# A change to a kernel

A Trainium2 kernel in Tile. Each change is traced through the code before it is run; then its result is given, and at the end why.

## The inputs

From the reference program:

~~~python
kernel_name = 'mk_adj_preln_d1_adj_512_0e1a82'
def setup_inputs(seed: int = 0):
    np.random.seed(seed)
    _w = jnp.asarray
    def _rec_inputs():
        import jax
        import jax.numpy as jnp
        _gk = jax.random.key(seed)
        x = -1.394e-06 + 0.9999 * jax.random.normal(jax.random.fold_in(_gk, 1), (32, 512, 512), jnp.float32)
        _a = jax.random.bernoulli(jax.random.fold_in(_gk, 2), 0.0078125, (32, 512, 512))
        _a = jnp.logical_or(_a, jnp.swapaxes(_a, -1, -2))
        _a = jnp.logical_or(_a, jnp.eye(512, dtype=bool))
        adj = _a.astype(jnp.int32)
        return x, adj
    x, adj = _rec_inputs()
    def _L0_gnn_setup():
        import jax, jax.numpy as jnp
        import numpy as np
        NEG_INF = -1000000000.0
        NEG_SLOPE = 0.2
        def gat_layer(x, mask, W, a_src, a_dst, bias, concat):
            B, N, _ = x.shape
            H, F = a_src.shape
            xl = (x @ W).reshape(B, N, H, F)
            asrc = jnp.einsum('bnhf,hf->bnh', xl, a_src)
            adst = jnp.einsum('bnhf,hf->bnh', xl, a_dst)
            e = jax.nn.leaky_relu(asrc[:, :, None, :] + adst[:, None, :, :], NEG_SLOPE)
            e = jnp.where(mask[..., None], e, NEG_INF)
            attn = jax.nn.softmax(e, axis=1)
            out = jnp.einsum('bsdh,bshf->bdhf', attn, xl)
            if concat:
                out = out.reshape(B, N, H * F)
            else:
                out = out.mean(axis=2)
            return out + bias
        key = jax.random.key(seed)
        ks = jax.random.split(key, 10)
        B, N, Din, Fh, H, Dout = (8, 1024, 512, 256, 4, 512)
        s = 0.05
        return {'adj': jax.random.randint(ks[0], (B, N, N), 0, 2, dtype=jnp.int32), 'x': jax.random.normal(ks[1], (B, N, Din), dtype=jnp.float32), 'W1': jax.random.normal(ks[2], (Din, H * Fh), dtype=jnp.float32) * s, 'att_src1': jax.random.normal(ks[3], (H, Fh), dtype=jnp.float32) * s, 'att_dst1': jax.random.normal(ks[4], (H, Fh), dtype=jnp.float32) * s, 'b1': jax.random.normal(ks[5], (H * Fh,), dtype=jnp.float32) * s, 'W2': jax.random.normal(ks[6], (H * Fh, Dout), dtype=jnp.float32) * s, 'att_src2': jax.random.normal(ks[7], (1, Dout), dtype=jnp.float32) * s, 'att_dst2': jax.random.normal(ks[8], (1, Dout), dtype=jnp.float32) * s, 'b2': jax.random.normal(ks[9], (Dout,), dtype=jnp.float32) * s}
    _L0_gnn_all = _L0_gnn_setup()
    _L0_gnn_in = {k: v for k, v in _L0_gnn_all.items() if k in ('W1', 'att_src1', 'att_dst1', 'b1', 'W2', 'att_src2', 'att_dst2', 'b2', )}
    del _L0_gnn_all
    return {
        "x": x,
        "adj": adj,
        "L0_gnn_W1": _L0_gnn_in["W1"],
        "L0_gnn_att_src1": _L0_gnn_in["att_src1"],
        "L0_gnn_att_dst1": _L0_gnn_in["att_dst1"],
        "L0_gnn_b1": _L0_gnn_in["b1"],
        "L0_gnn_W2": _L0_gnn_in["W2"],
        "L0_gnn_att_src2": _L0_gnn_in["att_src2"],
        "L0_gnn_att_dst2": _L0_gnn_in["att_dst2"],
        "L0_gnn_b2": _L0_gnn_in["b2"],
    }
~~~

## The kernel

This version passes the check below.

~~~python
from contextlib import ExitStack
import concourse.bass as bass
import concourse.tile as tile
from concourse import mybir
from concourse._compat import with_exitstack
from concourse.masks import make_identity
F32 = mybir.dt.float32
BF16 = mybir.dt.bfloat16
I32 = mybir.dt.int32
AF = mybir.ActivationFunctionType
OP = mybir.AluOpType
PSUM = bass.MemoryType.PSUM
DRAM = bass.MemoryType.DRAM
P = 128
EPS = 1e-5
SLOPE = 0.2
BIG = 2.0**100
def rows_of(ap, n):
    return bass.AP(tensor=ap.tensor, offset=ap.offset, ap=[[0, n], [1, ap.shape[-1]]])
@with_exitstack
def tile_gat(
    ctx: ExitStack,
    tc: tile.TileContext,
    x: bass.AP,
    adj: bass.AP,
    w1: bass.AP,
    as1: bass.AP,
    ad1: bass.AP,
    b1: bass.AP,
    w2: bass.AP,
    as2: bass.AP,
    ad2: bass.AP,
    b2: bass.AP,
    out: bass.AP,
):
    nc = tc.nc
    B, N, D = x.shape
    H, FH = as1.shape
    HF = H * FH
    DO = w2.shape[1]
    NT = N // P
    KT = D // P
    FT = HF // P
    FPH = FH // P
    W = FH + 2
    assert N == 512 and D == 512 and DO == D and FH == 256 and H == 4
    const = ctx.enter_context(tc.tile_pool(name="const", bufs=1))
    work = ctx.enter_context(tc.tile_pool(name="work", bufs=2))
    psum = ctx.enter_context(tc.tile_pool(name="psum", bufs=1, space=PSUM))
    dram = ctx.enter_context(tc.tile_pool(name="dram", bufs=2, space=DRAM))
    nc.scalar.preload_act_table_set("natural_log_exp_and_others")
    identf = const.tile([P, P], F32, name="identf")
    make_identity(nc, identf)
    identb = const.tile([P, P], BF16, name="identb")
    nc.vector.tensor_copy(identb, identf)
    diag = const.tile([P, P], BF16, name="diag")
    nc.vector.tensor_scalar_mul(diag, identf, BIG)
    half = const.tile([P, NT], F32, name="half")
    nc.vector.memset(half, -0.5)
    w1_sb = const.tile([P, KT, H, W], F32, name="w1_sb")
    KH = FT // 2
    W2H = DO // 2 + 1
    w2_sb = const.tile([P, 7, KH, W2H], F32, name="w2_sb")
    b1_sb = const.tile([P, FT], F32, name="b1_sb")
    b2_sb = const.tile([P, DO], F32, name="b2_sb")
    xl = const.tile([P, NT, H, W], F32, name="xl")
    xl2 = const.tile([P, NT, DO + 2], F32, name="xl2")
    def weights1():
        for k in range(KT):
            nc.sync.dma_start(
                w1_sb[:, k, :, 2:], w1[k * P : (k + 1) * P, :].rearrange("p (h f) -> p h f", h=H)
            )
        for h in range(H):
            for a, v in enumerate((as1, ad1)):
                bc = work.tile([P, FH], F32, tag="l", name=f"a1_{a}_{h}", bufs=3)
                nc.sync.dma_start(bc, rows_of(v[h], P))
                for k in range(KT):
                    junk = work.tile([P, FH], F32, tag="et", name=f"j1_{a}_{h}_{k}", bufs=2)
                    nc.vector.scalar_tensor_tensor(
                        junk, w1_sb[:, k, h, 2:], 1.0, bc, op0=OP.mult, op1=OP.mult,
                        accum_out=w1_sb[:, k, h, a : a + 1],
                    )
    def weights2():
        b11, b21, b22, b12 = (w2_sb[:, i] for i in (0, 1, 2, 6))
        at = {(0, 0): b11, (0, 1): b12, (1, 0): b21, (1, 1): b22}
        for (r, c), t in at.items():
            nc.sync.dma_start(
                t[:, :, 1 - c : W2H - c],
                w2[r * HF // 2 : (r + 1) * HF // 2, c * DO // 2 : (c + 1) * DO // 2].rearrange(
                    "(k p) f -> p k f", p=P
                ),
            )
        nc.sync.dma_start(b1_sb, b1.rearrange("(c p) -> p c", p=P))
        nc.sync.dma_start(b2_sb, rows_of(b2, P))
        part = const.tile([P, 2, FT, 2], F32, name="part")
        for a, v in enumerate((as2, ad2)):
            bc = work.tile([P, DO], F32, tag="l", name=f"a2_{a}", bufs=3)
            nc.sync.dma_start(bc, rows_of(v[0], P))
            for (r, c), t in at.items():
                for k in range(KH):
                    junk = work.tile([P, DO], F32, tag="et", name=f"j2_{a}_{r}_{c}_{k}", bufs=2)
                    nc.vector.scalar_tensor_tensor(
                        junk[:, : DO // 2], t[:, k, 1 - c : W2H - c], 1.0,
                        bc[:, c * DO // 2 : (c + 1) * DO // 2], op0=OP.mult, op1=OP.mult,
                        accum_out=part[:, a, r * KH + k, c : c + 1],
                    )
        for a in range(2):
            for r in range(2):
                g = part[:, a, r * KH : (r + 1) * KH, :]
                col = slice(0, 1) if a == 0 else slice(W2H - 1, W2H)
                nc.vector.tensor_add(at[r, a][:, :, col], g[:, :, 0:1], g[:, :, 1:2])
        t4, t1, t2, t3 = (w2_sb[:, i] for i in (3, 4, 5, 6))
        nc.vector.tensor_sub(t1, b12, b11)
        nc.vector.tensor_sub(t2, b22, t1)
        nc.vector.tensor_sub(t3, b22, b12)
        nc.vector.tensor_sub(t4, b21, t2)
    XT, ADJ, HT, MASK, MASKT = {}, {}, {}, {}, {}
    def load(b):
        XT[b] = []
        for t in range(NT):
            xt = work.tile([P, D], F32, tag="x", name=f"x{b}_{t}", bufs=4)
            nc.sync.dma_start(xt, x[b, t * P : (t + 1) * P, :])
            XT[b].append(xt)
    def load_adj(b):
        ADJ[b] = []
        for t in range(NT):
            a = work.tile([P, N], I32, tag="adj", name=f"adj{b}_{t}", bufs=2)
            nc.sync.dma_start(a, adj[b, t * P : (t + 1) * P, :])
            ADJ[b].append(a)
    def norm(b):
        stats = work.tile([P, NT, nc.vector.BN_STATS_DIM], F32, tag="stats", name=f"stats{b}")
        mv = work.tile([P, NT, nc.vector.BN_AGGR_DIM], F32, tag="mv", name=f"mv{b}")
        for t in range(NT):
            nc.vector.bn_stats(stats[:, t, :], XT[b][t])
            nc.vector.bn_aggr(mv[:, t, :], stats[:, t, :])
        rstd = work.tile([P, NT], F32, tag="rstd", name=f"rstd{b}")
        nc.vector.tensor_scalar_add(rstd, mv[:, :, 1], EPS)
        nc.gpsimd.tensor_tensor(rstd, rstd, half, op=OP.pow)
        yield
        HT[b] = work.tile([P, KT, N], F32, tag="ht", name=f"ht{b}", bufs=1)
        for t in range(NT):
            hn = XT[b][t]
            nc.vector.tensor_scalar(
                hn, hn, mv[:, t, 0:1], rstd[:, t : t + 1], op0=OP.subtract, op1=OP.mult
            )
            ps = psum.tile([P, KT, P], F32, tag="tp", name=f"pht{b}_{t}", bufs=2)
            for k in range(KT):
                nc.tensor.transpose(ps[:, k, :], hn[:, k * P : (k + 1) * P], identf)
            nc.scalar.activation(HT[b][:, :, t * P : (t + 1) * P], ps, AF.Relu)
            yield
        del XT[b]
    def masks(b):
        m = work.tile([P, NT, N], BF16, tag="m", name=f"m{b}", bufs=3)
        for t, a in enumerate(ADJ.pop(b)):
            nc.vector.tensor_scalar(m[:, t, :], a, 0.0, BIG, op0=OP.is_gt, op1=OP.mult)
        blocks = bass.AP(tensor=m.tensor, offset=m.offset, ap=[m.ap[0], [N + P, NT], [1, P]])
        nc.vector.tensor_max(blocks, blocks, diag[:, None, :].to_broadcast([P, NT, P]))
        MASK[b] = m
    def turned_masks(b):
        m = MASK[b]
        MASKT[b] = work.tile([P, NT, N], BF16, tag="mt", name=f"mt{b}", bufs=2)
        for d in range(NT):
            ps = psum.tile([P, N], BF16, tag="tp", name=f"pm{b}_{d}", bufs=2)
            for t in range(NT):
                nc.tensor.transpose(
                    ps[:, t * P : (t + 1) * P], m[:, t, d * P : (d + 1) * P], identb
                )
            nc.vector.tensor_scalar_add(MASKT[b][:, d, :], ps, -BIG)
            yield
    class Soft:
        def __init__(self, b, layer, cols, give):
            self.b, self.layer, self.cols_of, self.give = b, layer, cols, give
            self.g = 2 if layer == 1 else 1
            self.sc, self.lo, self.asr, self.r, self.rr, self.p = {}, {}, {}, {}, {}, {}
        def spread(self, v, rows, tag, more):
            name = f"{self.b}_{self.layer}_{more}"
            k = rows * NT
            ps = psum.tile([k, P], F32, tag="tp", name=f"p{tag}{name}", bufs=2)
            nc.tensor.transpose(ps, v, identf)
            sb = work.tile([k, P], F32, tag=f"r{tag}{k}", name=f"r{tag}{name}")
            nc.vector.tensor_copy(sb, ps)
            dr = dram.tile([k, P], F32, tag=f"d{tag}{k}", name=f"d{tag}{name}")
            nc.sync.dma_start(dr, sb)
            o = work.tile([P, 2, N], F32, tag=f"o{tag}", name=f"o{tag}{name}", bufs=2)
            nc.sync.dma_start(
                o[:, :rows].rearrange("p r n -> p (r n)"),
                bass.AP(tensor=dr.tensor, offset=dr.offset, ap=[[0, P], [1, rows * N]]),
            )
            return o
        def columns(self, i):
            n, lay = self.g, self.layer
            sc = work.tile([P, 2, n, NT], F32, tag=f"sc{lay}", name=f"sc{self.b}_{lay}_{i}", bufs=3)
            self.cols_of(sc, i)
            lo = work.tile([P, 2, n, NT], F32, tag=f"lo{lay}", name=f"lo{self.b}_{lay}_{i}", bufs=3)
            nc.vector.tensor_scalar_mul(lo[:, 0], sc[:, 0], 1.0 - SLOPE)
            nc.vector.tensor_scalar_mul(lo[:, 1], sc[:, 0], SLOPE)
            self.sc[i], self.lo[i] = sc, lo
        def rows(self, i):
            self.asr[i] = self.spread(
                self.sc[i][:, 0].rearrange("p h t -> p (h t)"), self.g, "as", i
            )
        def first(self, h):
            i, j = divmod(h, self.g)
            name = f"{self.b}_{self.layer}_{h}"
            ad = self.sc[i][:, 1, j, :]
            low = work.tile([P, NT], F32, tag="low", name=f"low{name}")
            tot = work.tile([P, NT], F32, tag="tot", name=f"tot{name}")
            for d in range(NT):
                e = work.tile([P, N], F32, tag="l", name=f"l{name}_{d}", bufs=3)
                nc.vector.tensor_scalar(e, self.asr[i][:, j, :], ad[:, d : d + 1], None, op0=OP.add)
                nc.vector.scalar_tensor_tensor(e, e, SLOPE, e, op0=OP.mult, op1=OP.max)
                nc.vector.tensor_tensor_reduce(
                    out=e, in0=e, in1=MASKT[self.b][:, d, :], scale=-1.0, scalar=BIG,
                    op0=OP.add, op1=OP.min, accum_out=low[:, d : d + 1],
                )
                nc.scalar.activation(
                    e, e, AF.Exp, bias=low[:, d : d + 1], scale=-1.0, accum_out=tot[:, d : d + 1]
                )
            nc.scalar.activation(tot, tot, AF.Ln)
            nc.vector.tensor_sub(low, low, tot)
            r = work.tile([P, 2, NT], F32, tag="r", name=f"r{name}")
            nc.vector.tensor_add(r[:, 0, :], ad, low)
            nc.vector.scalar_tensor_tensor(
                r[:, 1, :], ad, SLOPE, low, op0=OP.mult, op1=OP.add
            )
            self.r[h] = r
        def turn(self, h):
            self.rr[h] = self.spread(self.r.pop(h).rearrange("p i t -> p (i t)"), 2, "rr", h)
        def second(self, h):
            i, j = divmod(h, self.g)
            p = work.tile([P, NT, N], F32, tag="p", name=f"p{self.b}_{self.layer}_{h}", bufs=3)
            rr = self.rr.pop(h)
            lo = self.lo[i]
            for t in range(0, NT, 2):
                for u in (t, t + 1):
                    nc.vector.scalar_tensor_tensor(
                        p[:, u, :], rr[:, 0, :], lo[:, 0, j, u : u + 1], rr[:, 1, :],
                        op0=OP.add, op1=OP.max,
                    )
                    nc.scalar.activation(
                        p[:, u, :], p[:, u, :], AF.Exp, bias=lo[:, 1, j, u : u + 1]
                    )
                pp = p[:, t : t + 2, :]
                nc.vector.tensor_tensor(pp, pp, MASK[self.b][:, t : t + 2, :], op=OP.min)
            self.give(h, p)
    PS1, PS2, H1, LEFT = {}, {}, {}, {}
    def project1(b):
        ht = HT.pop(b)
        for hp in (0, 2):
            for t in range(NT):
                for h in (hp, hp + 1):
                    ps = psum.tile([P, 512], F32, tag="mm", name=f"pxl{b}_{t}_{h}", bufs=6)
                    for k in range(KT):
                        nc.tensor.matmul(
                            ps[:, :W], ht[:, k, t * P : (t + 1) * P], w1_sb[:, k, h, :],
                            start=(k == 0), stop=(k == KT - 1),
                        )
                    nc.scalar.activation(xl[:, t, h, :], ps[:, :W], AF.Copy)
                yield
    def cols1(sc, i):
        nc.vector.tensor_copy(
            sc, xl[:, :, 2 * i : 2 * i + 2, 0:2].rearrange("p t h c -> p c h t")
        )
    def gather1(b):
        H1[b] = work.tile([P, FT, N], F32, tag="h1", name=f"h1{b}", bufs=1)
        for h in range(H):
            p = PS1.pop((b, h))
            for f in range(FPH):
                g = h * FPH + f
                ps = psum.tile([P, 512], F32, tag="mm", name=f"po{b}_{g}", bufs=6)
                for s in range(NT):
                    nc.tensor.matmul(
                        ps, xl[:, s, h, 2 + f * P : 2 + (f + 1) * P], p[:, s, :],
                        start=(s == 0), stop=(s == NT - 1),
                    )
                bias = b1_sb[:, g : g + 1]
                e = work.tile([P, N], F32, tag="et", name=f"e{b}_{g}", bufs=2)
                nc.scalar.activation(e, ps, AF.Exp, bias=bias)
                nc.vector.tensor_scalar(e, e, 1.0, -1.0, op0=OP.min, op1=OP.add)
                nc.vector.scalar_tensor_tensor(
                    H1[b][:, g, :], ps, bias, e, op0=OP.add, op1=OP.max
                )
                yield
    def x2(b):
        if b < B - 1:
            return xl2
        return bass.AP(
            tensor=xl.tensor, offset=xl.offset, ap=[xl.ap[0], [DO + 2, NT], [1, DO + 2]]
        )
    def sums2(b):
        h1 = H1.pop(b)
        M = N // 2
        a11, a12 = h1[:, :KH, :M], h1[:, KH:, :M]
        a21, a22 = h1[:, :KH, M:], h1[:, KH:, M:]
        hs = work.tile([P, 3, KH, M], F32, tag="hs", name=f"hs{b}", bufs=1)
        s1, s2, s4 = (hs[:, i] for i in range(3))
        nc.vector.tensor_add(s1, a21, a22)
        nc.vector.tensor_sub(a21, a11, a21)
        nc.vector.tensor_sub(s2, s1, a11)
        nc.vector.tensor_sub(s4, a12, s2)
        LEFT[b] = {1: a11, 2: a12, 3: s4, 4: a22, 5: s1, 6: s2, 7: a21}
    RIGHT = {n: w2_sb[:, i] for i, n in enumerate((1, 2, 3, 4, 5, 6, 7))}
    def project2(b):
        left = LEFT.pop(b)
        v = x2(b)
        bank = {}
        def product(m, n, acc, first):
            if first:
                bank[m, acc] = psum.tile([P, 512], F32, tag="mm", name=f"pxm{b}_{m}{acc}", bufs=6)
            ps = bank[m, acc]
            for k in range(KH):
                nc.tensor.matmul(
                    ps[:, :W2H], left[n][:, k, m * P : (m + 1) * P], RIGHT[n][:, k, :],
                    start=(first and k == 0), stop=(k == KH - 1), skip_group_check=True,
                )
        def block(r, c, m):
            return v[:, 2 * r + m, c * W2H : (c + 1) * W2H]
        for m, n in (
            (0, 1), (0, 2), (0, 5), (1, 1), (0, 6), (1, 2), (1, 5),
            (0, 7), (1, 6), (0, 3), (0, 4), (1, 7), (1, 3), (1, 4),
        ):
            acc = {1: "a", 2: "g", 5: "b", 6: "a", 7: "a", 3: "b", 4: "a"}[n]
            product(m, n, acc, n in (1, 2, 5))
            ps = bank[m, acc][:, :W2H]
            if n in (1, 5, 6):
                to = {1: (0, 0), 5: (1, 1), 6: (0, 1)}[n]
                nc.scalar.activation(block(*to, m), ps, AF.Copy)
            elif n == 4:
                nc.scalar.activation(block(1, 0, m), ps, AF.Copy)
            else:
                to = block(*{2: (0, 0), 7: (1, 1), 3: (0, 1)}[n], m)
                nc.vector.tensor_add(to, ps, to)
            yield
    def cols2(b):
        def cols(sc, i):
            nc.vector.tensor_copy(sc[:, 0, 0, :], x2(b)[:, :, 0])
            nc.vector.tensor_copy(sc[:, 1, 0, :], x2(b)[:, :, DO + 1])
        return cols
    XR = {}
    def residual(b):
        XR[b] = []
        for d in range(0, NT, 2):
            xr = work.tile([P, 2, D], F32, tag="xr", name=f"xr{b}_{d}", bufs=2)
            for j in range(2):
                nc.sync.dma_start(xr[:, j, :], x[b, (d + j) * P : (d + j + 1) * P, :])
            XR[b].append(xr)
    def residual_bias(b):
        for xr in XR[b]:
            nc.vector.tensor_add(xr, xr, b2_sb[:, None, :].to_broadcast([P, 2, D]))
    def gather2(b):
        p = PS2.pop(b)
        v = x2(b)
        xrs = XR.pop(b)
        for d in range(NT):
            ps = psum.tile([P, 512], F32, tag="mm", name=f"po2{b}_{d}", bufs=6)
            for s in range(NT):
                nc.tensor.matmul(
                    ps, p[:, s, d * P : (d + 1) * P], v[:, s, 1 : DO + 1],
                    start=(s == 0), stop=(s == NT - 1),
                )
            to = xrs[d // 2][:, d % 2, :]
            nc.vector.tensor_tensor(to, ps, to, op=OP.add)
            nc.sync.dma_start(out[b, d * P : (d + 1) * P, :], to)
            yield
    def step(g):
        if g is not None:
            next(g, None)
    def rest(g):
        for _ in g or ():
            pass
    load(0)
    weights1()
    rest(norm(0))
    load_adj(0)
    masks(0)
    weights2()
    late = None
    def second_layer(b):
        return Soft(b, 2, cols2(b), lambda h, p: PS2.__setitem__(b, p))
    with tc.manual_schedule(engines={mybir.EngineType.PE}):
        for i in range(-1, B + 1):
            front = i + 2 < B
            nm = norm(i + 2) if front else None
            if front:
                load(i + 2)
                load_adj(i + 2)
                step(nm)
            if i >= 1:
                residual(i - 1)
            s1 = None
            if i + 1 < B:
                s1 = Soft(i + 1, 1, cols1, lambda h, p, b=i + 1: PS1.__setitem__((b, h), p))
                mt = turned_masks(i + 1)
                for n, _ in enumerate(project1(i + 1)):
                    if n == 0 and late:
                        late.turn(0)
                        late.second(0)
                    step(mt)
                    if n == 2 and 0 <= i:
                        sums2(i)
                    if n == 4 and 1 <= i:
                        residual_bias(i - 1)
                    if n == 3:
                        s1.columns(0)
                    if n == 4:
                        s1.rows(0)
                    if n == 5:
                        s1.first(0)
                    if n == 7:
                        s1.columns(1)
                        s1.first(1)
            else:
                if i < B:
                    sums2(i)
                    late.turn(0)
                late.second(0)
                residual_bias(i - 1)
            late = None
            last = i == B - 1
            plan = {}
            if s1:
                plan = {
                    1: lambda: s1.rows(1),
                    3: lambda: (s1.turn(0), s1.first(2)),
                    4: lambda: s1.second(0),
                    9: lambda: (s1.turn(1), s1.first(3)),
                    10: lambda: s1.second(1),
                    13: lambda: s1.turn(2),
                    14: lambda: s1.second(2),
                    16: lambda: s1.turn(3),
                }
            g2 = gather2(i - 1) if i >= 1 else iter(())
            c2 = project2(i) if 0 <= i < B else iter(())
            order = [g2] * 4 + [c2] * 14
            if last:
                order = [g2] * 2 + [c2] * 14 + [g2] * 2
            for n, g in enumerate(order, 1):
                next(g, None)
                if n in plan:
                    plan.pop(n)()
                if n in (2, 6, 10, 14):
                    step(nm)
                if last and n == 16:
                    late = second_layer(i)
                    late.columns(0)
                if last and n == 17:
                    late.rows(0)
                    late.first(0)
            rest(nm)
            if last:
                late.turn(0)
            if 0 <= i < B and not last:
                late = second_layer(i)
                late.columns(0)
            if i + 1 < B:
                for n, _ in enumerate(gather1(i + 1)):
                    if n == 1:
                        s1.second(3)
                    if n == 2 and late:
                        late.rows(0)
                        late.first(0)
                    if n == 4 and front:
                        masks(i + 2)
_INS = ["x", "adj"] + [
    f"L0_gnn_{n}" for n in ("W1", "att_src1", "att_dst1", "b1", "W2", "att_src2", "att_dst2", "b2")
]
def kernel(**inputs):
    import numpy as _np
    import concourse.bacc as _bacc
    import concourse.tile as _tile
    from concourse import mybir as _mybir
    from concourse.bass_utils import run_bass_kernel_spmd as _run
    nc = _bacc.Bacc("TRN2", target_bir_lowering=False, num_devices=1)
    arrays, args = {}, []
    for name in _INS:
        a = _np.ascontiguousarray(inputs[name])
        arrays[f"in_{name}_dram"] = a
        args.append(
            nc.dram_tensor(f"in_{name}_dram", a.shape, _mybir.dt.from_np(a.dtype), kind="ExternalInput").ap()
        )
    shape = inputs["x"].shape
    args.append(nc.dram_tensor("out_0_dram", shape, _mybir.dt.float32, kind="ExternalOutput").ap())
    with _tile.TileContext(nc) as tc:
        tile_gat(tc, *args)
    r = _run(nc, [arrays], core_ids=[0])
    return r.results[0]["out_0_dram"]
~~~

## The check

Each version is built for the chip and then run in the instruction-level simulator with its race detector on. The run must end, and the outputs must be finite and agree with the reference within bounds. A version can fail by a data race, a semaphore race, a deadlock, NaN or inf, wrong values, a read of memory that it has not written, or a refusal by the build. The simulator fills memory that was never written with NaN and refuses most reads of bytes that still belong to an earlier tile. Tile gives a tile its slot at its first write; tiles of one tag take their slots in the order in which the code first writes them, while other ready work may be reordered; a deadlock over slots is found when the kernel is built.

## Change 1, to the kernel above

~~~diff
--- before.py
+++ after.py
@@ -57,7 +57,8 @@
     nc.vector.tensor_scalar_mul(diag, identf, BIG)
     half = const.tile([P, NT], F32, name="half")
     nc.vector.memset(half, -0.5)
-    w1_sb = const.tile([P, KT, H, W], F32, name="w1_sb")
+    KQ = KT // 2
+    w1_sb = const.tile([P, 7, KQ, H // 2, W], F32, name="w1_sb")
     KH = FT // 2
     W2H = DO // 2 + 1
     w2_sb = const.tile([P, 7, KH, W2H], F32, name="w2_sb")
@@ -65,24 +66,39 @@
     b2_sb = const.tile([P, DO], F32, name="b2_sb")
     xl = const.tile([P, NT, H, W], F32, name="xl")
     xl2 = const.tile([P, NT, DO + 2], F32, name="xl2")
+    def halves(w_sb):
+        return {(0, 0): w_sb[:, 0], (0, 1): w_sb[:, 6], (1, 0): w_sb[:, 1], (1, 1): w_sb[:, 2]}
+    def sums_of_weights(w_sb):
+        b11, b21, b22, t4, t1, t2, t3 = (w_sb[:, i] for i in range(7))
+        nc.vector.tensor_sub(t1, t3, b11)
+        nc.vector.tensor_sub(t2, b22, t1)
+        nc.vector.tensor_sub(t3, b22, t3)
+        nc.vector.tensor_sub(t4, b21, t2)
     def weights1():
-        for k in range(KT):
-            nc.sync.dma_start(
-                w1_sb[:, k, :, 2:], w1[k * P : (k + 1) * P, :].rearrange("p (h f) -> p h f", h=H)
-            )
-        for h in range(H):
+        at = halves(w1_sb)
+        for c in range(2):
+            for r in range(2):
+                for k in range(KQ):
+                    row = (r * KQ + k) * P
+                    nc.sync.dma_start(
+                        at[r, c][:, k, :, 2:],
+                        w1[row : row + P, :].rearrange("p (j c f) -> p c j f", j=H // 2, c=2)[:, c],
+                    )
+    def scores1(j):
+        at = halves(w1_sb)
+        for c in range(2):
             for a, v in enumerate((as1, ad1)):
-                bc = work.tile([P, FH], F32, tag="l", name=f"a1_{a}_{h}", bufs=3)
-                nc.sync.dma_start(bc, rows_of(v[h], P))
-                for k in range(KT):
-                    junk = work.tile([P, FH], F32, tag="et", name=f"j1_{a}_{h}_{k}", bufs=2)
-                    nc.vector.scalar_tensor_tensor(
-                        junk, w1_sb[:, k, h, 2:], 1.0, bc, op0=OP.mult, op1=OP.mult,
-                        accum_out=w1_sb[:, k, h, a : a + 1],
-                    )
+                bc = work.tile([P, FH], F32, tag="l", name=f"a1_{a}_{j}_{c}", bufs=3)
+                nc.sync.dma_start(bc, rows_of(v[2 * j + c], P))
+                for r in range(2):
+                    for k in range(KQ):
+                        junk = work.tile([P, FH], F32, tag="xr", name=f"j1_{a}_{j}_{c}_{r}_{k}", bufs=2)
+                        nc.vector.scalar_tensor_tensor(
+                            junk, at[r, c][:, k, j, 2:], 1.0, bc, op0=OP.mult, op1=OP.mult,
+                            accum_out=at[r, c][:, k, j, a : a + 1],
+                        )
     def weights2():
-        b11, b21, b22, b12 = (w2_sb[:, i] for i in (0, 1, 2, 6))
-        at = {(0, 0): b11, (0, 1): b12, (1, 0): b21, (1, 1): b22}
+        at = halves(w2_sb)
         for (r, c), t in at.items():
             nc.sync.dma_start(
                 t[:, :, 1 - c : W2H - c],
@@ -98,7 +114,7 @@
             nc.sync.dma_start(bc, rows_of(v[0], P))
             for (r, c), t in at.items():
                 for k in range(KH):
-                    junk = work.tile([P, DO], F32, tag="et", name=f"j2_{a}_{r}_{c}_{k}", bufs=2)
+                    junk = work.tile([P, DO], F32, tag="xr", name=f"j2_{a}_{r}_{c}_{k}", bufs=2)
                     nc.vector.scalar_tensor_tensor(
                         junk[:, : DO // 2], t[:, k, 1 - c : W2H - c], 1.0,
                         bc[:, c * DO // 2 : (c + 1) * DO // 2], op0=OP.mult, op1=OP.mult,
@@ -109,11 +125,7 @@
                 g = part[:, a, r * KH : (r + 1) * KH, :]
                 col = slice(0, 1) if a == 0 else slice(W2H - 1, W2H)
                 nc.vector.tensor_add(at[r, a][:, :, col], g[:, :, 0:1], g[:, :, 1:2])
-        t4, t1, t2, t3 = (w2_sb[:, i] for i in (3, 4, 5, 6))
-        nc.vector.tensor_sub(t1, b12, b11)
-        nc.vector.tensor_sub(t2, b22, t1)
-        nc.vector.tensor_sub(t3, b22, b12)
-        nc.vector.tensor_sub(t4, b21, t2)
+        sums_of_weights(w2_sb)
     XT, ADJ, HT, MASK, MASKT = {}, {}, {}, {}, {}
     def load(b):
         XT[b] = []
@@ -177,7 +189,7 @@
             k = rows * NT
             ps = psum.tile([k, P], F32, tag="tp", name=f"p{tag}{name}", bufs=2)
             nc.tensor.transpose(ps, v, identf)
-            sb = work.tile([k, P], F32, tag=f"r{tag}{k}", name=f"r{tag}{name}")
+            sb = work.tile([k, P], F32, tag="spread", name=f"r{tag}{name}")
             nc.vector.tensor_copy(sb, ps)
             dr = dram.tile([k, P], F32, tag=f"d{tag}{k}", name=f"d{tag}{name}")
             nc.sync.dma_start(dr, sb)
@@ -244,19 +256,72 @@
                 nc.vector.tensor_tensor(pp, pp, MASK[self.b][:, t : t + 2, :], op=OP.min)
             self.give(h, p)
     PS1, PS2, H1, LEFT = {}, {}, {}, {}
-    def project1(b):
-        ht = HT.pop(b)
-        for hp in (0, 2):
+    def sums(b, a, kh, layer):
+        M = N // 2
+        a11, a12 = a[:, :kh, :M], a[:, kh:, :M]
+        a21, a22 = a[:, :kh, M:], a[:, kh:, M:]
+        hs = work.tile([P, 3, kh, M], F32, tag="hs", name=f"hs{b}_{layer}", bufs=1)
+        s1, s2, s4 = (hs[:, i] for i in range(3))
+        nc.vector.tensor_add(s1, a21, a22)
+        nc.vector.tensor_sub(a21, a11, a21)
+        nc.vector.tensor_sub(s2, s1, a11)
+        nc.vector.tensor_sub(s4, a12, s2)
+        LEFT[b, layer] = {1: a11, 2: a12, 3: s4, 4: a22, 5: s1, 6: s2, 7: a21}
+    def sevens(name, left, w_sb, kh, units, width, order):
+        bank = {}
+        for u, n in order:
+            m, right, to = units[u]
+            acc, first = {1: "a", 2: "g", 5: "b", 6: "a", 7: "a", 3: "b", 4: "a"}[n], n in (1, 2, 5)
+            if first:
+                bank[u, acc] = psum.tile([P, 512], F32, tag="mm", name=f"{name}_{u}{acc}", bufs=6)
+            ps = bank[u, acc][:, :width]
+            for k in range(kh):
+                nc.tensor.matmul(
+                    ps, left[n][:, k, m * P : (m + 1) * P], right(w_sb[:, n - 1], k),
+                    start=(first and k == 0), stop=(k == kh - 1), skip_group_check=True,
+                )
+            if n in (1, 5, 6):
+                nc.scalar.activation(to(*{1: (0, 0), 5: (1, 1), 6: (0, 1)}[n]), ps, AF.Copy)
+            elif n == 4:
+                nc.scalar.activation(to(1, 0), ps, AF.Copy)
+            else:
+                d = to(*{2: (0, 0), 7: (1, 1), 3: (0, 1)}[n])
+                nc.vector.tensor_add(d, ps, d)
+            yield
+    FOUR = (
+        (0, 1), (0, 5), (0, 2), (1, 1), (1, 2), (0, 6), (0, 3), (1, 5), (2, 1), (1, 6), (0, 7), (2, 5),
+        (3, 1), (1, 3), (1, 7), (0, 4), (2, 6), (3, 6), (2, 2), (1, 4), (3, 5), (2, 7), (3, 7), (2, 3),
+        (3, 2), (3, 3), (2, 4), (3, 4),
+    )
+    TWO = (
+        (0, 1), (1, 1), (1, 2), (1, 5), (0, 6), (1, 6), (0, 2), (0, 5), (0, 7), (1, 7), (1, 3), (0, 3),
+        (0, 4), (1, 4),
+    )
+    def project1_first():
+        ht = HT.pop(0)
+        at = halves(w1_sb)
+        for j in range(H // 2):
             for t in range(NT):
-                for h in (hp, hp + 1):
-                    ps = psum.tile([P, 512], F32, tag="mm", name=f"pxl{b}_{t}_{h}", bufs=6)
+                for c in range(2):
+                    ps = psum.tile([P, 512], F32, tag="mm", name=f"pxl0_{t}_{j}_{c}", bufs=6)
                     for k in range(KT):
                         nc.tensor.matmul(
-                            ps[:, :W], ht[:, k, t * P : (t + 1) * P], w1_sb[:, k, h, :],
+                            ps[:, :W], ht[:, k, t * P : (t + 1) * P],
+                            at[k // KQ, c][:, k % KQ, j, :],
                             start=(k == 0), stop=(k == KT - 1),
                         )
-                    nc.scalar.activation(xl[:, t, h, :], ps[:, :W], AF.Copy)
+                    nc.scalar.activation(xl[:, t, 2 * j + c, :], ps[:, :W], AF.Copy)
                 yield
+    def project1(b):
+        units = [
+            (
+                m,
+                lambda w, k, j=j: w[:, k, j, :],
+                lambda r, c, m=m, j=j: xl[:, 2 * r + m, 2 * j + c, :],
+            )
+            for j in range(H // 2) for m in range(2)
+        ]
+        yield from sevens(f"pxl{b}", LEFT.pop((b, 1)), w1_sb, KQ, units, W, FOUR)
     def cols1(sc, i):
         nc.vector.tensor_copy(
             sc, xl[:, :, 2 * i : 2 * i + 2, 0:2].rearrange("p t h c -> p c h t")
@@ -274,7 +339,7 @@
                         start=(s == 0), stop=(s == NT - 1),
                     )
                 bias = b1_sb[:, g : g + 1]
-                e = work.tile([P, N], F32, tag="et", name=f"e{b}_{g}", bufs=2)
+                e = work.tile([P, N], F32, tag="xr", name=f"e{b}_{g}", bufs=2)
                 nc.scalar.activation(e, ps, AF.Exp, bias=bias)
                 nc.vector.tensor_scalar(e, e, 1.0, -1.0, op0=OP.min, op1=OP.add)
                 nc.vector.scalar_tensor_tensor(
@@ -287,50 +352,17 @@
         return bass.AP(
             tensor=xl.tensor, offset=xl.offset, ap=[xl.ap[0], [DO + 2, NT], [1, DO + 2]]
         )
-    def sums2(b):
-        h1 = H1.pop(b)
-        M = N // 2
-        a11, a12 = h1[:, :KH, :M], h1[:, KH:, :M]
-        a21, a22 = h1[:, :KH, M:], h1[:, KH:, M:]
-        hs = work.tile([P, 3, KH, M], F32, tag="hs", name=f"hs{b}", bufs=1)
-        s1, s2, s4 = (hs[:, i] for i in range(3))
-        nc.vector.tensor_add(s1, a21, a22)
-        nc.vector.tensor_sub(a21, a11, a21)
-        nc.vector.tensor_sub(s2, s1, a11)
-        nc.vector.tensor_sub(s4, a12, s2)
-        LEFT[b] = {1: a11, 2: a12, 3: s4, 4: a22, 5: s1, 6: s2, 7: a21}
-    RIGHT = {n: w2_sb[:, i] for i, n in enumerate((1, 2, 3, 4, 5, 6, 7))}
     def project2(b):
-        left = LEFT.pop(b)
         v = x2(b)
-        bank = {}
-        def product(m, n, acc, first):
-            if first:
-                bank[m, acc] = psum.tile([P, 512], F32, tag="mm", name=f"pxm{b}_{m}{acc}", bufs=6)
-            ps = bank[m, acc]
-            for k in range(KH):
-                nc.tensor.matmul(
-                    ps[:, :W2H], left[n][:, k, m * P : (m + 1) * P], RIGHT[n][:, k, :],
-                    start=(first and k == 0), stop=(k == KH - 1), skip_group_check=True,
-                )
-        def block(r, c, m):
-            return v[:, 2 * r + m, c * W2H : (c + 1) * W2H]
-        for m, n in (
-            (0, 1), (0, 2), (0, 5), (1, 1), (0, 6), (1, 2), (1, 5),
-            (0, 7), (1, 6), (0, 3), (0, 4), (1, 7), (1, 3), (1, 4),
-        ):
-            acc = {1: "a", 2: "g", 5: "b", 6: "a", 7: "a", 3: "b", 4: "a"}[n]
-            product(m, n, acc, n in (1, 2, 5))
-            ps = bank[m, acc][:, :W2H]
-            if n in (1, 5, 6):
-                to = {1: (0, 0), 5: (1, 1), 6: (0, 1)}[n]
-                nc.scalar.activation(block(*to, m), ps, AF.Copy)
-            elif n == 4:
-                nc.scalar.activation(block(1, 0, m), ps, AF.Copy)
-            else:
-                to = block(*{2: (0, 0), 7: (1, 1), 3: (0, 1)}[n], m)
-                nc.vector.tensor_add(to, ps, to)
-            yield
+        units = [
+            (
+                m,
+                lambda w, k: w[:, k, :],
+                lambda r, c, m=m: v[:, 2 * r + m, c * W2H : (c + 1) * W2H],
+            )
+            for m in range(2)
+        ]
+        yield from sevens(f"pxm{b}", LEFT.pop((b, 2)), w2_sb, KH, units, W2H, TWO)
     def cols2(b):
         def cols(sc, i):
             nc.vector.tensor_copy(sc[:, 0, 0, :], x2(b)[:, :, 0])
@@ -368,99 +400,131 @@
     def rest(g):
         for _ in g or ():
             pass
+    def at_step(plan, n):
+        for f in plan.pop(n, ()):
+            f()
+    def finish(plan):
+        for n in sorted(plan):
+            at_step(plan, n)
+    def first_layer(b):
+        return Soft(b, 1, cols1, lambda h, p: PS1.__setitem__((b, h), p))
+    def second_layer(b):
+        return Soft(b, 2, cols2(b), lambda h, p: PS2.__setitem__(b, p))
     load(0)
     weights1()
+    load_adj(0)
     rest(norm(0))
-    load_adj(0)
+    scores1(0)
     masks(0)
-    weights2()
-    late = None
-    def second_layer(b):
-        return Soft(b, 2, cols2(b), lambda h, p: PS2.__setitem__(b, p))
+    scores1(1)
     with tc.manual_schedule(engines={mybir.EngineType.PE}):
+        load(1)
+        load_adj(1)
+        nm, mt, s1 = norm(1), turned_masks(0), first_layer(0)
+        for n, _ in enumerate(project1_first()):
+            if n >= 4:
+                step(mt)
+            if n == 3:
+                s1.columns(0)
+            if n == 4:
+                s1.rows(0)
+        step(nm)
+        weights2()
+        sums_of_weights(w1_sb)
+        s1.columns(1)
+        step(nm)
+        s1.first(0)
+        s1.rows(1)
+        step(nm)
+        s1.turn(0)
+        s1.first(1)
+        s1.second(0)
+        step(nm)
+        s1.turn(1)
+        s1.first(2)
+        s1.second(1)
+        step(nm)
+        late = None
         for i in range(-1, B + 1):
             front = i + 2 < B
-            nm = norm(i + 2) if front else None
-            if front:
-                load(i + 2)
-                load_adj(i + 2)
-                step(nm)
-            if i >= 1:
-                residual(i - 1)
-            s1 = None
-            if i + 1 < B:
-                s1 = Soft(i + 1, 1, cols1, lambda h, p, b=i + 1: PS1.__setitem__((b, h), p))
-                mt = turned_masks(i + 1)
-                for n, _ in enumerate(project1(i + 1)):
-                    if n == 0 and late:
-                        late.turn(0)
-                        late.second(0)
-                    step(mt)
-                    if n == 2 and 0 <= i:
-                        sums2(i)
-                    if n == 4 and 1 <= i:
-                        residual_bias(i - 1)
-                    if n == 3:
-                        s1.columns(0)
-                    if n == 4:
-                        s1.rows(0)
-                    if n == 5:
-                        s1.first(0)
-                    if n == 7:
-                        s1.columns(1)
-                        s1.first(1)
-            else:
+            last = i == B - 1
+            if i >= 0:
+                if front:
+                    load(i + 2)
+                    load_adj(i + 2)
+                    nm = norm(i + 2)
+                    step(nm)
+                if i >= 1:
+                    residual(i - 1)
+                if i + 1 < B:
+                    s1 = first_layer(i + 1)
+                    mt = turned_masks(i + 1)
+                    plan = {n: [lambda: step(mt)] for n in (4, 8, 12, 16)}
+                    if late:
+                        plan[2] = [lambda: late.turn(0), lambda: late.second(0)]
+                    if i >= 1:
+                        plan[14] = [lambda: residual_bias(i - 1)]
+                    plan[20] = [lambda: s1.columns(0)]
+                    plan[24] = [lambda: s1.rows(0), lambda: s1.first(0)]
+                    plan[28] = [lambda: s1.columns(1), lambda: s1.first(1)]
+                    for n, _ in enumerate(project1(i + 1), 1):
+                        at_step(plan, n)
+                else:
+                    s1 = None
+                    residual_bias(i - 1)
+                plan = {}
                 if i < B:
-                    sums2(i)
-                    late.turn(0)
-                late.second(0)
-                residual_bias(i - 1)
-            late = None
-            last = i == B - 1
-            plan = {}
-            if s1:
-                plan = {
-                    1: lambda: s1.rows(1),
-                    3: lambda: (s1.turn(0), s1.first(2)),
-                    4: lambda: s1.second(0),
-                    9: lambda: (s1.turn(1), s1.first(3)),
-                    10: lambda: s1.second(1),
-                    13: lambda: s1.turn(2),
-                    14: lambda: s1.second(2),
-                    16: lambda: s1.turn(3),
-                }
-            g2 = gather2(i - 1) if i >= 1 else iter(())
-            c2 = project2(i) if 0 <= i < B else iter(())
-            order = [g2] * 4 + [c2] * 14
-            if last:
-                order = [g2] * 2 + [c2] * 14 + [g2] * 2
-            for n, g in enumerate(order, 1):
-                next(g, None)
-                if n in plan:
-                    plan.pop(n)()
-                if n in (2, 6, 10, 14):
-                    step(nm)
-                if last and n == 16:
+                    plan[1] = [lambda: sums(i, H1.pop(i), KH, 2)]
+                if s1:
+                    for n, f in (
+                        (1, lambda: s1.rows(1)),
+                        (3, lambda: s1.turn(0)), (3, lambda: s1.first(2)),
+                        (4, lambda: s1.second(0)),
+                        (9, lambda: s1.turn(1)), (9, lambda: s1.first(3)),
+                        (10, lambda: s1.second(1)),
+                        (13, lambda: s1.turn(2)),
+                        (14, lambda: s1.second(2)),
+                        (16, lambda: s1.turn(3)),
+                    ):
+                        plan.setdefault(n, []).append(f)
+                if front:
+                    for n in (2, 6, 10, 14):
+                        plan.setdefault(n, []).append(lambda: step(nm))
+                order = [gather2(i - 1) if i >= 1 else iter(())] * 4
+                if last:
+                    at_step(plan, 1)
+                    plan = {
+                        14: [lambda: late.columns(0)],
+                        15: [lambda: late.rows(0), lambda: late.first(0)],
+                        18: [lambda: late.turn(0), lambda: late.second(0)],
+                    }
+                    late = second_layer(i)
+                    order = [project2(i)] * 14 + order
+                elif i < B:
+                    order += [project2(i)] * 14
+                for n, g in enumerate(order, 1):
+                    next(g, None)
+                    at_step(plan, n)
+                if i < B and not last:
                     late = second_layer(i)
                     late.columns(0)
-                if last and n == 17:
-                    late.rows(0)
-                    late.first(0)
-            rest(nm)
-            if last:
-                late.turn(0)
-            if 0 <= i < B and not last:
-                late = second_layer(i)
-                late.columns(0)
             if i + 1 < B:
+                plan = {}
+                if late:
+                    plan[2] = [lambda: late.rows(0), lambda: late.first(0)]
+                if i + 2 == B:
+                    plan[6] = [lambda: late.turn(0)]
+                    plan[7] = [lambda: late.second(0)]
+                if i < 0:
+                    plan[0] = [lambda: s1.turn(2), lambda: s1.first(3), lambda: s1.second(2)]
+                    plan[2] = [lambda: s1.turn(3), lambda: s1.second(3)]
+                else:
+                    plan[1] = [lambda: s1.second(3)]
+                if front:
+                    plan.setdefault(3, []).append(lambda: sums(i + 2, HT.pop(i + 2), KQ, 1))
+                    plan.setdefault(4, []).append(lambda: masks(i + 2))
                 for n, _ in enumerate(gather1(i + 1)):
-                    if n == 1:
-                        s1.second(3)
-                    if n == 2 and late:
-                        late.rows(0)
-                        late.first(0)
-                    if n == 4 and front:
-                        masks(i + 2)
+                    at_step(plan, n)
 _INS = ["x", "adj"] + [
     f"L0_gnn_{n}" for n in ("W1", "att_src1", "att_dst1", "b1", "W2", "att_src2", "att_dst2", "b2")
 ]
~~~

### Trace

1. Hunks in diff order.
- `w1_sb` becomes [P,7,2,2,258] F32.
- `halves` and `sums_of_weights` are new; `weights1` loads four quarters; `scores1` is split off, with `junk` on tag "xr".
- `weights2` uses `halves`, with `junk` on "xr".
- `spread` staging moves to one tag, "spread".
- `sums`, `sevens`, `FOUR`, `TWO`, `project1_first` and `project1` are new or rewritten; they touch "hs", PSUM "mm" (6 slots), `xl` and `ht`.
- `e` of `gather1` moves to "xr".
- `project2` goes through `sevens`.
- The prologue and loop are rescheduled.

2. SBUF in bytes per partition, each tile rounded up to 32.
- const: identf 512, identb 256, diag 256, half 32, w1_sb 28896, w2_sb 28800, b1 32, b2 2048, xl 16512, xl2 8224, part 128. Sum 85696.
- work, large tags: l 6144, x 8192, adj 4096, ht 8192, m 12288, mt 8192, spread 1024, oas 8192, orr 8192, p 24576, h1 16384, hs 12288, xr 8192.
- work, small tags: stats 192, mv 64, rstd 64, sc1/lo1 384, sc2/lo2 192, low/tot/r 192. `BN_STATS_DIM` and `BN_AGGR_DIM` are not printed; 6 and 2 are assumed. Work sum 127040.
- The total is 212736. The Trainium skill, "SBUF — State Buffer", gives 224 KiB less 16 KiB of scratch, about 212992. The kernel fits with at most 256 bytes left.
- PSUM stays at 2 + 6 = 8 banks, and 258 columns fit one bank.

3. Weight layout. `"p (j c f) -> p c j f"` with `[:, c]` places head `2*j+c` in column half c. `row = (r*KQ+k)*P` gives rows 0, 128 for r=0 and 256, 384 for r=1. `scores1` uses `v[2*j+c]` and writes columns 0 and 1 through `accum_out` for both j. Slots 0, 1, 2 and 6 are thus full over all 258 columns before `sums_of_weights(w1_sb)` reads them. `project1_first` reads `at[k // KQ, c][:, k % KQ, j, :]`, which matches.

4. Does `sums_of_weights` damage B12 too early? `t3` is slot 6, which holds B12. `t1 = t3 - b11` precedes `t3 = b22 - t3`, so the four values equal those of the removed lines. For `w1_sb` the call is traced after the whole of `project1_first`, and Tile tracks that write-after-read. No later code reads slot 6 as B12.

5. Product order in `sevens`. The constraints are 1→6→7→4 in bank a, 5→3 in bank b, and copy before add: 1 before 2, 5 before 7, 6 before 3.
- FOUR: unit 0 runs 1,5,2,6,3,7,4; unit 1 runs 1,2,5,6,3,7,4; unit 2 runs 1,5,6,2,7,3,4; unit 3 runs 1,6,5,7,2,3,4.
- TWO: unit 0 runs 1,6,2,5,7,3,4; unit 1 runs 1,2,5,6,7,3,4.
All six sequences satisfy every constraint. Each accumulator has its own tile, opened with `start=(first and k == 0)`. The Trainium skill, "PSUM — Partial Sum Buffer", allows a synchronised read in mid-group. The target `xl[:, 2*r+m, 2*j+c, :]` covers nodes r·256+m·128, the same columns that `left[n]` selects.

6. Can "mm" run out in FOUR? Lifetimes by step are 0a 1–16, 0b 2–7, 0g 3, 1a 4–20, 1g 5, 1b 8–14, 2a 9–27, 2b 12–24, 3a 13–28, 2g 19, 3b 21–26, 3g 25. At step 13 the live set is 0a, 1a, 1b, 2a, 2b, 3a, which is exactly 6. The next new tile comes at step 19, after 1b and 0a are done. Slots come from a free pool, and nothing in the plan of `project1` takes "mm". The peak equals the slot count without exceeding it.

7. Reads of `xl`. `columns(0)` at step 20 reads heads 0 and 1, which are units 0 and 1, finished at steps 16 and 20. `columns(1)` runs at 28, after the last product. `step(mt)` at 4, 8, 12, 16 completes `MASKT` before `first(0)` at 24. In the prologue n=4..7 gives four steps of `mt`, and `columns(0)` at n=3 follows j=0.

8. Single-slot tags.
- "hs" alternates: `sums(i+2,…,1)` in `gather1(i+1)` follows `project2(i)`, and `sums(i,…,2)` at order step 1 follows `project1(i+1)`. At i=31 the previous user is `project2(30)`.
- "ht": five `step(nm)` calls fill `HT[1]` after `project1_first`. In the loop one call plus steps 2, 6, 10, 14 come after `project1(i+1)` has read the old tile.
- "h1": `gather1(i+1)` follows `project2(i)`.
Every release lies earlier in the fixed TensorE order than the write that needs it.

9. Tag "xr", two slots, now with four kinds of user. The order is junk tiles, `e` of `gather1(0)` and `gather1(1)`, `residual(0)` at i=1, freed by the output DMAs of `gather2(0)` at steps 1–4, then `e` of `gather1(2)`. At i=31 there is no `gather1`, and `residual(31)` follows `gather2(30)`. Each `e` and each `xr` tile is written whole before its first read.

10. Tag "p", three slots. The prologue writes `second(0)` and `second(1)`; `second(2)` comes at n=0, and `second(3)` at n=2, once head 0 (g=0,1) is issued. `PS1` is popped for head 2 at g=4 and head 3 at g=6, both after they are set. In a middle trip the late tile from step 2 is freed by `gather2` before `second(2)` at 14. At i=30 `late.second(0)` stands at n=7, after the last matmul of `gather1(31)`.

11. Tags "r", "oas", "orr" and "spread", two slots each. `turn(0)` precedes `first(2)` and `turn(1)` precedes `first(3)` in the loop. In the prologue each `turn` frees an `r` before a third is needed. `late.rows(0)` needs the slot of `asr[0]`, freed by `first(1)`. A "spread" tile of 4 or 8 partitions lives for one copy and one DMA. No chain of waits returns to its start.

12. `late` by hand. It is None at i=-1 and at the head of i=0. At i=1 `plan[2]` turns layer 2 of graph 0. At i=30 graph 29 is turned in `project1`, and graph 30 at n=6 and 7 of `gather1`. At i=31 `sums` runs through `at_step(plan, 1)`; `project2(31)` writes the `xl` view, last read by `gather1(31)`, while `gather2(30)` reads `xl2` at steps 15–18; `second(0)` at 18 sets `PS2[31]` for i=32. `masks(i+2)` finds slot of graph i-1 freed at `plan[2]`.

13. Operands. The new additions read one PSUM and one SBUF input on VectorE, and the copies run on ScalarE. Everything is fp32, so the extra sums in layer 1 add only rounding of fp32 size.

14. Weighing. No step led to a failure. The riskiest new access is the in-place overwrite of slot 6 of `w1_sb`, closed by `sums_of_weights(w1_sb)` standing after the loop over `project1_first()`. The possible faults rank as follows: a refusal for space, given the thin margin and assumed padding, then a slot deadlock at the six-bank peak. Neither follows from the printed lines. The forecast is that the version passes.

Verdict before the run: it passes the check (chance of passing: 74 in 100).

### Result

The version passed the check.

## Why change 1 passed

A near version read memory that it had not written, or went out of bounds:

~~~text
RuntimeError: Attempt to read data for sbuf tensor ht1_528 (id: 131) accessed memory that's potentially conflicting with
  - ht0_121 (line 152, id: 27)
~~~

From that version to this one:

~~~diff
--- before.py
+++ after.py
@@ -429,4 +429,5 @@
             if n == 4:
                 s1.rows(0)
+        step(nm)
         weights2()
         sums_of_weights(w1_sb)
~~~

The tight place is the single-slot tag in `HT[b] = work.tile([P, KT, N], F32, tag="ht", name=f"ht{b}", bufs=1)`, together with the count of `step(nm)` calls for graph 1.

`norm` yields once after `rstd` and once per t, so 1 + 4 = 5 steps are needed to fill `HT[1]`. The prologue has exactly five, and the first is the `step(nm)` before `weights2()`. No `rest(nm)` follows, and at i=0 `nm = norm(i + 2)` replaces the generator.

Without that line there are four steps: t=0, 1, 2 are written and the activation for t=3, node columns 384 to 511, is never issued. `sums(i + 2, HT.pop(i + 2), KQ, 1)` at i=-1 then reads `a21` and `a22`, columns 256 to 511. Those last 128 columns of the one slot still hold graph 0's tile. The message names this pair, `ht1_528` read against `ht0_121`; the reading instruction is likely `nc.vector.tensor_add(s1, a21, a22)`.

The deciding rule is that, for most reads, a tile must be written wherever it is read. The count comes from the code, the refusal from the message. The earlier kernel was covered by `rest(nm)`; here the loop gives five steps too, one after `load_adj` and four at 2, 6, 10, 14. On a chip (not run) the near version would likely project stale values for those nodes.

The trace in hindsight. Step 8 decided it: it counted five `step(nm)` calls filling `HT[1]`, and one plus steps 2, 6, 10, 14 in the loop. It did not print the need, 1 + 4 yields, but the count matches.

One clause of step 8 was false: in the loop the first `step(nm)` stands before `project1(i + 1)`, not after it. That call stops at the yield after `rstd` and does not write the "ht" tile, so the conclusion holds; only steps 2, 6, 10, 14 write it.

Step 2 rested on guesses: 6 and 2 for `BN_STATS_DIM` and `BN_AGGR_DIM`, and 32-byte padding. Its sums recount to 85696, 127040 and 212736. The result settles both open doubts for the build: the kernel fits, and the peak of 6 live "mm" tiles, reached at steps 13 and 14, gives no deadlock.

To carry over. When a change replaces the draining of a generator with hand-placed single steps, count the yields against the steps on every path, the prologue included. With a one-slot tag, a missing step leaves part of the tile holding the previous tile's bytes.
